# A change to a kernel

A Trainium2 kernel in raw Bass. Each change is traced through the code before it is run; then its result is given, and at the end why.

## The inputs

From the reference program:

~~~python
kernel_name = 'mk_cond_resid_d4_seqx_r4_20ee24'
~~~

The reference program's inputs, by name, type and shape:

~~~text
x: float32 [4, 512, 512]
cond_2048: float32 [4, 512]
L0_cond_W_emb: float32 [512, 1024]
L0_cond_b_emb: float32 [1024]
L0_cond_g_norm: float32 [512]
L0_cond_W_qkv: float32 [512, 1536]
L0_cond_g_q: float32 [32]
L0_cond_g_k: float32 [32]
L0_cond_W_out: float32 [512, 512]
L1_cond_W_ih: float32 [512, 1536]
L1_cond_W_hh: float32 [512, 1536]
L1_cond_b_ih: float32 [1536]
L1_cond_b_hh: float32 [1536]
L3_cond_b: float32 [512]
~~~

## The kernel

This version passes the check below. Parts that the changes do not touch are left out, as marked.

~~~python
import concourse.bass as bass
from concourse import mybir
from contextlib import ExitStack
F32 = mybir.dt.float32
ALU = mybir.AluOpType
ACT = mybir.ActivationFunctionType
AX = mybir.AxisListType
B, T, D, HEADS = 4, 512, 512, 16
P = 128
C = D // P
NG = 4
DH = D // HEADS
TAPS = B
PAD = TAPS - 1
TP = T + PAD
TB = T // P
NI = C * B
EPS = 1e-6
R_COND, R_GN, R_B3, R_BES, R_BEH, R_BI, R_BH, R_GQ, R_GK = 0, 4, 5, 6, 7, 8, 11, 14, 15
class Queue:
    def __init__(self, sem):
        self.sem, self.items, self.at, self.dmas = sem, [], {}, []
    def add(self, name, waits, fn, dmas=1):
        assert name not in self.at, name
        self.items.append((name, waits, fn))
        self.at[name] = len(self.items)
        self.dmas.append(dmas)
    def run(self, eng, passes, apart=None):
        if isinstance(self.sem, list):
            for sem, n in zip(self.sem, self.dmas):
                eng.sem_inc(sem, 16 * n)
        else:
            eng.sem_inc(self.sem, len(self.items))
        if passes == 1:
            self.one_pass(eng, 0, apart, alone=True)
        else:
            with eng.Fori(0, passes) as it:
                self.one_pass(eng, it, apart)
    def one_pass(self, eng, it, apart, alone=False):
        passed = {}
        for i, (name, waits, fn) in enumerate(self.items):
            for w in waits:
                q, other, before = w if len(w) == 3 else (*w, False)
# ... lines 44 to 48 left out
                else:
# ... lines 50 to 54 left out
                    sem, value = q.sem, it * total + (total + n)
                eng.wait_ge(sem, value)
                if apart is not None:
                    eng.sem_inc(apart, 1)
            done = fn(eng, it)
            if isinstance(self.sem, list):
                for d in done:
                    d.then_inc(self.sem[i], 16)
                assert len(done) == self.dmas[i]
            else:
                done.then_inc(self.sem, 1)
def regroup(src, dst):
    return (src.rearrange("p (g c j) -> p c g j", g=NG, c=C), dst.rearrange("p (c g j) -> p c g j", g=NG, c=C))
def load_rows(eng, dst, src):
    rows = src.rearrange("(g c j) n -> g j c n", g=NG, c=C)
    return [eng.dma_start(dst[32 * g:32 * g + 32], rows[g]) for g in range(NG)]
def build(nc, x, cond, W_emb, b_emb, g_norm, W_qkv, g_q, g_k, W_out, W_ih, W_hh, b_ih, b_hh, b3, out):
    with ExitStack() as ctx:
        def sb(name, shape):
            return ctx.enter_context(nc.sbuf_tensor(name, shape, F32))
        def sem(name):
            return ctx.enter_context(nc.semaphore(name))
        bank = [ctx.enter_context(nc.psum_tensor(f"bank{i}", [P, 512], F32)) for i in range(8)]
        whh = sb("whh", [P, C, 3 * D])
        seq = sb("seq", [P, NI, TP])
        ident = sb("ident", [P, P])
        vecT = sb("vecT", [P, C, 32])
        bias_g = sb("bias_g", [P, 3, C])
        tap = sb("tap", [P, TAPS, NI, 2])
        b3x = sb("b3x", [P, NI, 2])
        arena = sb("arena", [P, 48 * (T + 1)])
        arena2 = sb("arena2", [P, NI * TP])
        gi = arena[:].rearrange("p (t i) -> p t i", i=48)
        seq2 = arena2[:].rearrange("p (i t) -> p i t", i=NI)
        wih = arena2[:, 0:C * 3 * D].rearrange("p (c n) -> p c n", c=C)
        at = [0]
        def take(n):
            at[0] += n
            assert at[0] <= 48 * T
            return arena[:, at[0] - n:at[0]]
        wqkv = take(C * 3 * D).rearrange("p (c n) -> p c n", c=C)
# ... lines 96 to 109 left out
        NP = 8
# ... lines 111 to 120 left out
        seq5 = seq[:].rearrange("p (h b c) t -> p h b c t", h=2, b=B)
        def seq_at(c, b):
            return seq5[:, c // 2, bass.ds(b, 1), c % 2, PAD:TP]
        NS, QK, SS, OB = 3, 5, 6, 7
        OBANK = [1, 4, 6, 5]
        LAG = 3
        NM = HEADS * TB
        MC = NG * TB
        wq = wqkv.rearrange("p k (s c n) -> p k s c n", s=3, c=C)
        wo = wout.rearrange("p k (c n) -> p k c n", c=C)
        def phase(name, batches, attend, prepare):
# ... lines 132 to 134 left out
            first = batches[0]
            def following(b):
                return b + (first + 1)
            def own(b):
                return b + first
            def load_x():
                qs_.add("x", [(qa, "xp3", True), (qa, "sq3", True)],
                        lambda e, b: [e.dma_start(x_nat, xv[bass.ds(following(b), 1)].rearrange("a p t n -> p (a t) n"))])
            def scale_now():
                qv.add("cur", [(qv, f"mod{C - 1}")], lambda e, b: e.tensor_copy(
                    cur, modT[:].rearrange("p s c b -> p (s c) b")[:, :, bass.ds(following(b), 1)]
                    .rearrange("p (s c) b -> p s (c b)", s=2)))
# ... lines 147 to 152 left out
            def group(t):
                def copy(e, b):
                    src, dst = regroup(x_nat[:, t, :], xp[:, t, :])
                    return e.activation(dst, src, ACT.Copy)
                qa.add(f"xp{t}", [(qs_, "x"), (qg, "o23", True)], copy)
            def transposes(e, dst, c):
                for t in range(TB):
                    last = e.transpose(dst[:, 128 * t:128 * t + 128], xp[:, t, 128 * c:128 * c + 128], ident[:])
                return last
# ... lines 162 to 167 left out
            def scale_x(t):
                qv.add(f"xn{t}", [(qa, "rsx"), (qp, "tx3")],
                       lambda e, b: e.tensor_scalar(xp[:, t, :], xp[:, t, :], rsx[:, t:t + 1], None, ALU.mult))
# ... lines 171 to 185 left out
            def tiles_done(c):
                return (qp, f"S{MC * (c - 2) + MC - 1}") if c >= 2 else (
                    (qp, f"S{NM - 1}", True) if c else (qp, f"S{3 * MC - 1}"))
            def pbank(s):
                return QK if attend or s == 0 else OB
# ... lines 191 to 221 left out
            def mask(c, g):
                qg.add(f"qm{c}{g}", [(qv, f"qn{c}"), (qv, f"maskn{NG - 1}"), tiles_done(c)],
                       lambda e, b: e.tensor_scalar(qm[:, c % 2, g, :], qn, maskn[:, g:g + 1], 1.0,
                                                    ALU.mult, ALU.mult))
            def before(q, name, m, n):
                return (q, f"{name}{m - n}") if m >= n else (q, f"{name}{NM + m - n}", True)
            def slot(m):
                return slice(m % NP, m % NP + 1)
            def products(m):
                c, g, t = m // MC, m // TB % NG, m % TB
                free = (qa, f"e{m - NS}") if m >= NS else (qv, "o10", True) if m == 1 else (qa, f"e{NM - 1}", True)
                qp.add(f"S{m}", [(qg, f"qm{c}3", c == 0), (qv, f"kn{c}", c == 0), free],
                       lambda e, b: e.matmul(bank[m % NS][:], qm[:, c % 2, g, 128 * t:128 * t + 128], kT[:, c % 2, :],
                                             start=True, stop=True))
                qv.add(f"mn{m}", [(qp, f"S{m}"), before(qa, "e", m, NP)],
                       lambda e, b: e.tensor_reduce(mn[:, slot(m)], bank[m % NS][:], AX.X, ALU.min))
# ... lines 238 to 263 left out
            def values(c):
# ... lines 265 to 273 left out
                qa.add(f"oe{c}", [(qp, f"pv{c}"), (qv, "o13", True)],
                       lambda e, b: e.activation(oT[:, c, :], bank[OB][:], ACT.Copy))
            def oproj(c, chunks):
                def products(e, b):
                    for k in chunks:
                        last = e.matmul(bank[OBANK[c]][:], wo[:, k, c], oT[:, k, :], start=k == 0, stop=k == C - 1)
                    return last
                return products
            def project_o_early(c):
                prior = ((qa, f"e{NM - 1}"), (qv, f"p{NM - 1}"))[c]
                qp.add(f"op{c}early", [(qa, "oe2"), prior], oproj(c, range(C - 1)))
            def project_o(c):
                prior = [[], [], [(qa, "kl0"), (qa, "kl3")], [(qv, "kn0"), (qv, "kn3")]][c]
                qp.add(f"op{c}", [(qa, "oe3")] + prior, oproj(c, range(C - 1 if c < 2 else 0, C)))
                tmp = xp[:, c, :]
                qv.add(f"o1{c}", [(qp, f"op{c}"), (qg, f"o2{c}", True)],
                       lambda e, b: e.tensor_tensor(tmp, bank[OBANK[c]][:], oT[:, c, :], ALU.add))
                qg.add(f"o2{c}", [(qv, f"o1{c}"), (qa, f"xr{c}", True)],
                       lambda e, b: e.tensor_tensor(seq_at(c, own(b)), seq_at(c, own(b)),
                                                    tmp.rearrange("p (a t) -> p a t", a=1), ALU.add))
# ... lines 294 to 310 left out
            def load_weights():
                qs_.add("wqkv", [], lambda e, b: load_rows(e, whh[:], W_qkv), NG)
                qs_.add("wout", [], lambda e, b: load_rows(e, v_nat, W_out), NG)
# ... lines 314 to 328 left out
            def modulation():
# ... lines 330 to 344 left out
                for c in range(C):
                    qv.add(f"mod{c}", [(qv, f"scale{c}")], lambda e, b, c=c: e.tensor_scalar(
                        modT[:, 0, c, :], modT[:, 0, c, :], vecT[:, c, R_GN:R_GN + 1], None, ALU.mult))
            def regroup_all(name, src, dst, queues, waits, order):
                for i in order:
                    a, d = regroup(src[:, i * D:i * D + D], dst[:, i * D:i * D + D])
                    if queues[i % len(queues)] is qa:
                        qa.add(f"{name}{i}", waits, lambda e, b, a=a, d=d: e.activation(d, a, ACT.Copy))
                    else:
                        qv.add(f"{name}{i}", waits, lambda e, b, a=a, d=d: e.tensor_copy(d, a))
            def flat(v):
                return v.rearrange("p c n -> p (c n)")
            def spread_vectors():
                for q in range(2):
                    qv.add(f"bias{q}", [(qv, "vecT")], lambda e, b, q=q: e.tensor_tensor(
                        bias_g[:, q, :], vecT[:, :, R_BI + q], vecT[:, :, R_BH + q], ALU.add))
# ... lines 361 to 441 left out
            if attend and not prepare:
                qs_.add("wih", [(qp, "k3")], lambda e, b: load_rows(e, wqkv, W_ih), NG)
                regroup_all("ih", flat(wqkv), flat(wih), (qa, qv), [(qs_, "wih"), (qp, "pv3")], range(3 * C))
            if attend:
# ... lines 446 to 448 left out
            with nc.Block() as block:
                @block.sync
                def _(e):
                    if attend and prepare:
                        for d in load_rows(e, whh[:], W_hh):
                            d.then_inc(s_whh, 16)
                    qs_.run(e, passes)
                    if not prepare:
                        e.wait_ge(s_whh, NG * 16)
                @block.scalar
                def _(e):
                    e.preload_act_table_set("natural_log_exp_and_others")
                    qw.run(e, passes)
                    qa.run(e, passes)
                @block.vector
                def _(e):
                    qv.run(e, passes)
                @block.gpsimd
                def _(e):
                    qg.run(e, passes, apart=s_apart)
                @block.tensor
                def _(e):
                    qp.run(e, passes)
# ... lines 472 to 474 left out
        phase("most", list(range(B - 1)), attend=True, prepare=True)
        phase("last", [B - 1], attend=True, prepare=False)
        ga, gv, gp = Queue(sem("gi_act")), Queue(sem("gi_dve")), Queue(sem("gi_pe"))
        wi = wih.rearrange("p k (q c n) -> p k q c n", q=3, c=C)
        gi6 = arena[:, 0:48 * T].rearrange("p (t q h b c) -> p t q h b c", q=3, h=2, b=B, c=2)
        for i in range(3 * C):
            q, c = i // C, i % C
            def prod(e, b, i=i, q=q, c=c):
                for k in range(C):
                    last = e.matmul(bank[i % 6][:], wi[:, k, q, c], seq_at(k, b), start=k == 0, stop=k == C - 1)
                return last
            qe = (ga, gv)[i % 2]
            gp.add(f"g{i}", [(qe, f"g{i - 6}") if i >= 6 else (qe, f"g{i + 6}", True)], prod)
            dst = gi6[:, :, q, c // 2, :, c % 2]
            if i % 2 == 0:
                ga.add(f"g{i}", [(gp, f"g{i}")], lambda e, b, i=i, q=q, c=c, dst=dst: e.activation(
                    dst[:, :, bass.ds(b, 1)], bank[i % 6][:].rearrange("p (t a) -> p t a", a=1), ACT.Identity,
                    bias=bias_g[:, q, c:c + 1]))
            else:
                gv.add(f"g{i}", [(gp, f"g{i}")], lambda e, b, i=i, q=q, c=c, dst=dst: e.tensor_scalar(
                    dst[:, :, bass.ds(b, 1)], bank[i % 6][:].rearrange("p (t a) -> p t a", a=1),
                    bias_g[:, q, c:c + 1], None, ALU.add))
        with nc.Block() as block:
            @block.tensor
            def _(e):
                gp.run(e, B)
            @block.scalar
            def _(e):
                ga.run(e, B)
            @block.vector
            def _(e):
                gv.run(e, B)
        used = [0]
        prob_flat = prob[:].rearrange("p a t -> p (a t)")
        def tile(shape):
            n = 1
            for d in shape[1:]:
                n *= d
            used[0] += n
            assert used[0] <= NP * T
            v = prob_flat[:, used[0] - n:used[0]]
            return v if len(shape) == 2 else v.rearrange("p (a b) -> p a b", a=shape[1])
        hb = tile([P, 2, 4 * NI])
        tr_rz = tile([P, 2, P])
        s_rz_ = tile([P, 2 * NI])
        gin = tile([P, 2, 2 * NI])
        r_d0 = tile([P, 3 * NI])
        n_d1 = tile([P, 2, 3 * 64])
        scA = tile([P, 3 * NI])
        m_d0 = tile([P, 4 * NI])
        z_d1 = tile([P, 4 * NI])
        prd = tile([P, 2, TAPS * NI * 2])
        st = {n: sem(n) for n in ("s_clear", "s_h", "s_rz", "s_n", "s_tr", "s_sum", "s_sig", "s_pre", "s_gi",
                                  "s_tanh", "s_x3", "s_pool")}
        RZ, BN = ((0, 0), (1, 2)), (3, 4)
        N_CLEAR = 23
        def every(ap, n):
            return ap.rearrange("p (i s) -> p i s", s=n)
        def of_half(tile_, h, w):
            return tile_[:, w * h:w * h + w]
        OB0, NOB, NNAT = 5, 3, 6
        POOL_OPS = 9
# ... lines 537 to 541 left out
        def out_turn(e):
            for i, (t, b) in enumerate(units):
                if b == 0:
                    e.wait_ge(st["s_pool"], POOL_OPS * (P // 2) * (t + 1))
                if i >= NOB:
                    e.wait_ge(s_nat[(i - NOB) % 2], (i - NOB) // 2 + 1)
                for c in range(C):
                    last = e.transpose(
                        bank[OB0 + i % NOB][:].rearrange("p (g c j) -> p g c j", g=NG, c=C)[:, :, c, :],
                        seq5[:, c // 2, b, c % 2, P * t:P * t + P], ident[:])
                last.then_inc(s_turned, 1)
        def out_copy(e, odd, copy):
            for i in range(odd, len(units), 2):
                if i >= NNAT:
                    e.wait_ge(s_store[i % NNAT], 16 * (i // NNAT))
                e.wait_ge(s_turned, i + 1)
                copy(nat[:, i % NNAT, :], bank[OB0 + i % NOB][:]).then_inc(s_nat[odd], 1)
        def out_store(e):
            for i, (t, b) in enumerate(units):
                e.wait_ge(s_nat[i % 2], i // 2 + 1)
                e.dma_start(out[b, P * t:P * t + P, :], nat[:, i % NNAT, :]).then_inc(s_store[i % NNAT], 16)
            for i in range(NNAT):
                e.wait_ge(s_store[i], 16 * len(range(i, len(units), NNAT)))
        with nc.Block() as block:
            @block.sync
            def _(e):
                out_store(e)
            @block.vector
            def _(e):
                c = st["s_clear"]
                for v in (r_d0[:], m_d0[:], n_d1[:], bank[0][:, 0:P], bank[1][:, 0:P], bank[2][:, 0:P],
                          bank[3][:, 0:64], bank[4][:, 0:64], seq2[:, :, 0:PAD], gi[:, T, :]):
                    e.memset(v, 0.0).then_inc(c, 1)
                e.memset(z_d1[:], -1.0).then_inc(c, 1)
                e.wait_ge(c, 11)
                e.memset(every(z_d1[:], 4)[:, :, 0], 0.0).then_inc(c, 1)
                e.memset(every(r_d0[:], 3)[:, :, 1], 1.0).then_inc(c, 1)
                for h in range(2):
                    for b in range(B):
                        e.tensor_copy(n_d1[:, h, 6 * b:6 * b + 6].rearrange("p (i s) -> p i s", s=3)[:, :, 1],
                                      vecT[:, 2 * h:2 * h + 2, R_BH + 2]).then_inc(c, 1)
                for h in range(2):
                    src = vecT[:, 2 * h:2 * h + 2, 0:B].rearrange("p c b -> p b c")
                    dst = [of_half(v, h, 2 * NI).rearrange("p (b c s) -> p b c s", b=B, c=2)
                           for v in (hb[:, 0, :], m_d0)]
                    e.tensor_copy(dst[0][:, :, :, 3], src)
                    e.tensor_copy(dst[1][:, :, :, 2], src).then_inc(c, 1)
                e.wait_ge(c, N_CLEAR)
                with e.Fori(0, T // 2) as it:
                    for u in range(2):
                        t = it * 2 + u
                        t1 = e.snap(t + 1)
                        half = (e.snap(2 * t + 1), e.snap(2 * t + 2))
                        turned = [e.snap(4 * t + i) for i in (1, 2, 3, 4)]
                        h4 = e.snap(2 * t + 4)
                        now = e.snap(t + PAD)
                        def turn_rz(h):
                            e.wait_ge(st["s_rz"], half[h])
                            e.transpose(tr_rz[:, h, :].rearrange("p (q i c) -> p q c i", c=2, q=2),
                                        bank[RZ[h][u]][:, 0:P].rearrange("p (q c i) -> p q c i", q=2, c=2)
                                        ).then_inc(st["s_tr"], 1)
                        def add_input(h):
                            e.wait_ge(st["s_tr"], turned[(0, 2)[h]])
                            e.tensor_tensor(of_half(s_rz_, h, NI).rearrange("p (q i) -> p q i", q=2),
                                            tr_rz[:, h, :].rearrange("p (q i) -> p q i", q=2)[:, :, 0:8],
                                            gin[:, u, :].rearrange("p (q h i) -> p h q i", q=2, h=2)[:, h],
                                            ALU.add).then_inc(st["s_sum"], 1)
                        def turn_n(h):
                            e.wait_ge(st["s_n"], half[h])
                            e.transpose(n_d1[:, h, :].rearrange("p (i c s) -> p c i s", c=2, s=3)[:, :, :, 0],
                                        bank[BN[h]][:, 0:64].rearrange("p (c i) -> p c i", c=2)
                                        ).then_inc(st["s_tr"], 1)
                        def scan_a(h):
                            e.wait_ge(st["s_tr"], turned[(1, 3)[h]])
                            e.wait_ge(st["s_sig"], half[h])
                            e.tensor_tensor_scan(of_half(scA, h, 24), of_half(r_d0, h, 24), n_d1[:, h, 0:24], 0.0,
                                                 ALU.mult, ALU.add).then_inc(st["s_pre"], 1)
                        def scan_b(h):
                            e.wait_ge(st["s_tanh"], half[h])
                            e.tensor_tensor_scan(of_half(hb[:, 1 - u, :], h, 2 * NI), of_half(m_d0, h, 2 * NI),
                                                 of_half(z_d1, h, 2 * NI), 0.0, ALU.subtract, ALU.mult
                                                 ).then_inc(st["s_h"], 1)
                        turn_rz(0)
                        e.wait_ge(st["s_gi"], t1)
                        add_input(0)
                        turn_n(0)
                        scan_a(0)
                        turn_rz(1)
                        scan_b(0)
                        add_input(1)
                        turn_n(1)
                        scan_a(1)
                        scan_b(1)
                        e.wait_ge(st["s_h"], h4)
                        e.tensor_tensor(seq[:, :, bass.ds(now, 1)], seq[:, :, bass.ds(now, 1)],
                                        every(hb[:, 1 - u, :], 4)[:, :, 3:4], ALU.add).then_inc(st["s_x3"], 1)
                out_copy(e, 1, lambda d, s: e.tensor_copy(d, s))
            @block.scalar
            def _(e):
                e.wait_ge(st["s_clear"], N_CLEAR)
                e.preload_act_table_set("sigmoid_and_others")
                n_in = n_d1[:, :, 0:24].rearrange("p h (i s) -> p h i s", s=3)[:, :, :, 2]
                e.sem_inc(st["s_h"], 2)
                def bring(t, u):
                    e.activation(gin[:, u:u + 1, :], gi[:, bass.ds(t, 1), 0:2 * NI], ACT.Copy)
                    e.activation(n_in, gi[:, bass.ds(t, 1), 2 * NI:3 * NI].rearrange("p a (h i) -> p (a h) i", h=2),
                                 ACT.Copy).then_inc(st["s_gi"], 1)
                bring(0, 0)
                with e.Fori(0, T // 2) as it:
                    for u in range(2):
                        t = it * 2 + u
                        half = (e.snap(2 * t + 1), e.snap(2 * t + 2))
                        h4, following = e.snap(2 * t + 4), e.snap(t + 1)
                        for h in range(2):
                            e.wait_ge(st["s_sum"], half[h])
                            e.activation(every(of_half(r_d0, h, 24), 3)[:, :, 2], of_half(s_rz_, h, NI)[:, 0:8],
                                         ACT.Sigmoid).then_inc(st["s_sig"], 1)
                            e.activation(every(of_half(z_d1, h, 2 * NI), 4)[:, :, 2], of_half(s_rz_, h, NI)[:, 8:16],
                                         ACT.Sigmoid)
                            e.wait_ge(st["s_pre"], half[h])
                            pre = every(of_half(scA, h, 24), 3)[:, :, 2:3]
                            dst = of_half(m_d0, h, 2 * NI).rearrange("p (i a s) -> p i a s", a=2, s=2)
                            e.activation(dst[:, :, :, 1], pre.broadcast_to([P, 8, 2]), ACT.Tanh, scale=-1.0
                                         ).then_inc(st["s_tanh"], 1)
                        bring(following, 1 - u)
                        e.wait_ge(st["s_h"], h4)
                        e.activation(every(m_d0[:], 4)[:, :, 2], every(hb[:, 1 - u, :], 4)[:, :, 3], ACT.Copy)
                out_copy(e, 0, lambda d, s: e.activation(d, s, ACT.Copy))
            @block.tensor
            def _(e):
                e.wait_ge(st["s_clear"], N_CLEAR)
                wv = whh[:].rearrange("p c (q G n) -> p c q G n", q=3, G=NG)
                with e.Fori(0, T // 2) as it:
                    for u in range(2):
                        t = it * 2 + u
                        half = (e.snap(2 * t + 1), e.snap(2 * t + 2))
                        hv = hb[:, u, :].rearrange("p (h b c s) -> p h b c s", h=2, c=2, s=4)
                        def products(dst, gates, h, chunks):
                            n = (gates.stop - gates.start) * 64
                            for k in chunks:
                                for G in range(NG):
                                    last = e.matmul(bank[dst][32 * G:32 * G + B, 0:n], hv[:, k // 2, :, k % 2, 3],
                                                    wv[:, k, gates, G, 64 * h:64 * h + 64],
                                                    start=k == 0, stop=k == C - 1)
                            return last
                        rz, n = slice(0, 2), slice(2, 3)
                        e.wait_ge(st["s_h"], half[0])
                        products(RZ[0][u], rz, 0, (0, 1))
                        products(BN[0], n, 0, (0, 1))
                        products(RZ[1][u], rz, 1, (0,))
                        e.wait_ge(st["s_h"], half[1])
                        products(RZ[0][u], rz, 0, (2, 3)).then_inc(st["s_rz"], 1)
                        products(BN[0], n, 0, (2, 3)).then_inc(st["s_n"], 1)
                        products(RZ[1][u], rz, 1, (1, 2, 3)).then_inc(st["s_rz"], 1)
                        products(BN[1], n, 1, range(C)).then_inc(st["s_n"], 1)
                out_turn(e)
            @block.gpsimd
            def _(e):
                e.wait_ge(st["s_clear"], N_CLEAR)
                s = st["s_pool"]
                def wait(sem_, n):
                    e.wait_ge(sem_, n)
                    e.sem_inc(s_apart, 1)
                with e.Fori(0, T // 2) as it:
                    t = e.snap(it * 2)
                    t3 = e.snap(it * 2 + PAD)
                    wait(st["s_x3"], it * 2 + 2)
                    def conv(src, n):
                        for k in range(TAPS):
                            w = 2 * NI
                            last = e.tensor_tensor(prd[:, 0, w * k:w * k + w].rearrange("p (i s) -> p i s", s=2),
                                                   tap[:, k], src[:, :, bass.ds(t + k, 2)], ALU.mult)
                        last.then_inc(s, 1)
                        wait(s, it * POOL_OPS + n)
                        e.tensor_tensor(prd[:, 1, 0:64], prd[:, 0, 0:64], prd[:, 0, 64:128], ALU.add).then_inc(s, 1)
                        wait(s, it * POOL_OPS + n + 1)
                        e.tensor_tensor(prd[:, 1, 64:96], prd[:, 1, 0:32], prd[:, 1, 32:64], ALU.add).then_inc(s, 1)
                        wait(s, it * POOL_OPS + n + 2)
                    part = prd[:, 1, 64:96].rearrange("p (i s) -> p i s", s=2)
                    conv(seq, 1)
                    e.tensor_tensor(seq2[:, :, bass.ds(t3, 2)], seq[:, :, bass.ds(t3, 2)], part, ALU.add).then_inc(s, 1)
                    wait(s, it * POOL_OPS + 4)
                    conv(seq2, 5)
                    e.tensor_tensor(prd[:, 1, 96:128].rearrange("p (i s) -> p i s", s=2), part, b3x[:], ALU.add).then_inc(s, 1)
                    wait(s, it * POOL_OPS + 8)
                    e.tensor_tensor(seq[:, :, bass.ds(t, 2)], seq2[:, :, bass.ds(t3, 2)],
                                    prd[:, 1, 96:128].rearrange("p (i s) -> p i s", s=2), ALU.add).then_inc(s, 1)
                    wait(s, it * POOL_OPS + 9)
_INS = ['x', 'cond_2048', 'L0_cond_W_emb', 'L0_cond_b_emb', 'L0_cond_g_norm', 'L0_cond_W_qkv', 'L0_cond_g_q',
        'L0_cond_g_k', 'L0_cond_W_out', 'L1_cond_W_ih', 'L1_cond_W_hh', 'L1_cond_b_ih', 'L1_cond_b_hh', 'L3_cond_b']
def kernel(**inputs):
# ... lines 733 to 737 left out
    for name in _INS:
        a = np.ascontiguousarray(inputs[name])
        arrays[f"in_{name}"] = a
        args.append(nc.dram_tensor(f"in_{name}", a.shape, mybir.dt.from_np(a.dtype), kind="ExternalInput").ap())
    args.append(nc.dram_tensor("out_0", (B, T, D), F32, kind="ExternalOutput").ap())
# ... lines 743 to 746 left out
~~~

## The check

Each version is built for the chip and then run in the instruction-level simulator with its race detector on. The run must end, and the outputs must be finite and agree with the reference within bounds. A version can fail by a data race, a semaphore race, a deadlock, NaN or inf, wrong values, a read of memory that it has not written, or a refusal by the build. The simulator fills memory that was never written with NaN and refuses most reads of bytes that still belong to an earlier tile.

## Change 1, to the kernel above

~~~diff
--- before.py
+++ after.py
@@ -441,7 +441,6 @@
                     f(*args)
             if attend and not prepare:
                 qs_.add("wih", [(qp, "k3")], lambda e, b: load_rows(e, wqkv, W_ih), NG)
-                regroup_all("ih", flat(wqkv), flat(wih), (qa, qv), [(qs_, "wih"), (qp, "pv3")], range(3 * C))
             if attend:
                 for c in range(C):
                     project_o(c)
@@ -455,6 +454,7 @@
                     qs_.run(e, passes)
                     if not prepare:
                         e.wait_ge(s_whh, NG * 16)
+                        e.wait_ge(qs_.sem[qs_.at["wih"] - 1], 2 * NG * 16)
                 @block.scalar
                 def _(e):
                     e.preload_act_table_set("natural_log_exp_and_others")
@@ -474,36 +474,88 @@
         phase("first", [-1], attend=False, prepare=True)
         phase("most", list(range(B - 1)), attend=True, prepare=True)
         phase("last", [B - 1], attend=True, prepare=False)
-        ga, gv, gp = Queue(sem("gi_act")), Queue(sem("gi_dve")), Queue(sem("gi_pe"))
-        wi = wih.rearrange("p k (q c n) -> p k q c n", q=3, c=C)
-        gi6 = arena[:, 0:48 * T].rearrange("p (t q h b c) -> p t q h b c", q=3, h=2, b=B, c=2)
-        for i in range(3 * C):
-            q, c = i // C, i % C
-            def prod(e, b, i=i, q=q, c=c):
-                for k in range(C):
-                    last = e.matmul(bank[i % 6][:], wi[:, k, q, c], seq_at(k, b), start=k == 0, stop=k == C - 1)
-                return last
-            qe = (ga, gv)[i % 2]
-            gp.add(f"g{i}", [(qe, f"g{i - 6}") if i >= 6 else (qe, f"g{i + 6}", True)], prod)
-            dst = gi6[:, :, q, c // 2, :, c % 2]
-            if i % 2 == 0:
-                ga.add(f"g{i}", [(gp, f"g{i}")], lambda e, b, i=i, q=q, c=c, dst=dst: e.activation(
-                    dst[:, :, bass.ds(b, 1)], bank[i % 6][:].rearrange("p (t a) -> p t a", a=1), ACT.Identity,
-                    bias=bias_g[:, q, c:c + 1]))
-            else:
-                gv.add(f"g{i}", [(gp, f"g{i}")], lambda e, b, i=i, q=q, c=c, dst=dst: e.tensor_scalar(
-                    dst[:, :, bass.ds(b, 1)], bank[i % 6][:].rearrange("p (t a) -> p t a", a=1),
-                    bias_g[:, q, c:c + 1], None, ALU.add))
+        SLOT, RING, HALF = 384, 16, 8
+        w_ih = wqkv
+        gi_n = arena[:, 6144:6144 + (T + 1) * NI].rearrange("p (t i) -> p t i", i=NI)
+        stg = arena[:, 14352:14352 + 2 * NG * SLOT].rearrange("p (s g n) -> p s g n", s=2, g=NG)
+        bias_rz = arena[:, 17424:17424 + 2 * D].rearrange("p (q n) -> p q n", q=2)
+        ring = arena[:, 18448:18448 + RING * SLOT].rearrange("p (s n) -> p s n", s=RING)
+        bias_hh = arena2[:, 0:2 * D].rearrange("p (q n) -> p q n", q=2)
+        w_n = arena2[:, 2 * D:2 * D + C * D].rearrange("p (k n) -> p k n", k=C)
+        gi_d = nc.dram_tensor("gi_d", (B, T, NG, SLOT), F32).ap()
+        gi_units = [(t, b) for t in range(TB) for b in range(B)]
+        g_bias, g_sum = sem("g_bias"), sem("g_sum")
+        g_rz, g_n = sem("g_rz"), sem("g_n")
+        g_add, g_act, g_wn = sem("g_add"), sem("g_act"), sem("g_wn")
+        g_store = [sem("g_store0"), sem("g_store1")]
+        NB = 3
+        def broadcast(v):
+            return v.rearrange("(a n) -> a n", a=1).broadcast_to([P, v.shape[0]])
         with nc.Block() as block:
+            @block.sync
+            def _(e):
+                e.dma_start(bias_rz.rearrange("p q n -> p (q n)"), broadcast(b_ih[0:2 * D])).then_inc(g_bias, 16)
+                e.dma_start(bias_hh.rearrange("p q n -> p (q n)"), broadcast(b_hh[0:2 * D])).then_inc(g_bias, 16)
+                for i in range(2):
+                    for g in range(NG):
+                        e.dma_start(stg[:, i, g, 0:256].rearrange("p (h a n) -> p h a n", h=2, a=2)[:, :, 1, :],
+                                    broadcast(b_hh[2 * D + P * g:2 * D + P * g + P]).rearrange("p (h n) -> p h n", h=2)
+                                    ).then_inc(g_bias, 16)
+                for i, (t, b) in enumerate(gi_units):
+                    e.wait_ge(g_add, 2 * i + 2)
+                    e.dma_start(gi_d[b, P * t:P * t + P].rearrange("t g n -> t (g n)"),
+                                stg[:, i % 2].rearrange("p g n -> p (g n)")).then_inc(g_store[i % 2], 16)
+                for i in range(2):
+                    e.wait_ge(g_store[i], 16 * len(range(i, len(gi_units), 2)))
             @block.tensor
             def _(e):
-                gp.run(e, B)
+                for i, (t, b) in enumerate(gi_units):
+                    rows = slice(PAD + P * t, PAD + P * t + P)
+                    for q in range(2):
+                        u = 2 * i + q
+                        if u >= NB:
+                            e.wait_ge(g_add, u - NB + 1)
+                        for k in range(C):
+                            last = e.matmul(bank[u % NB][:], seq5[:, k // 2, b, k % 2, rows], w_ih[:, k, q * D:q * D + D],
+                                            start=k == 0, stop=k == C - 1)
+                        last.then_inc(g_rz, 1)
+                    c, u = b, i
+                    if u >= NB:
+                        e.wait_ge(g_act, u - NB + 1)
+                    if u == 0:
+                        e.wait_ge(g_wn, C)
+                    for k in range(C):
+                        last = e.matmul(bank[NB + u % NB][:], w_n[:, k, P * c:P * c + P], seq5[:, k // 2, :, k % 2, rows],
+                                        start=k == 0, stop=k == C - 1)
+                    last.then_inc(g_n, 1)
+            @block.vector
+            def _(e):
+                e.wait_ge(g_bias, 16 * (2 + 2 * NG))
+                e.tensor_tensor(bias_rz, bias_rz, bias_hh, ALU.add).then_inc(g_sum, 1)
+                e.memset(ring.rearrange("p s n -> p (s n)"), 0.0)
+                e.memset(gi_n[:, T, :], 0.0)
+                e.wait_ge(g_sum, 1)
+                for i, (t, b) in enumerate(gi_units):
+                    if i >= 2:
+                        e.wait_ge(g_store[i % 2], 16 * (i // 2))
+                    for q in range(2):
+                        u = 2 * i + q
+                        dst = (stg[:, i % 2, :, 0:256].rearrange("p g (h a n) -> p g h a n", h=2, a=2)[:, :, :, 0, :],
+                               stg[:, i % 2, :, 256:SLOT].rearrange("p g (h n) -> p g h n", h=2))[q]
+                        e.wait_ge(g_rz, u + 1)
+                        e.tensor_tensor(dst, bank[u % NB][:].rearrange("p (g h n) -> p g h n", g=NG, h=2),
+                                        bias_rz[:, q, :].rearrange("p (g h n) -> p g h n", g=NG, h=2), ALU.add
+                                        ).then_inc(g_add, 1)
             @block.scalar
             def _(e):
-                ga.run(e, B)
-            @block.vector
-            def _(e):
-                gv.run(e, B)
+                for k in range(C):
+                    src, dst = regroup(w_ih[:, k, 2 * D:3 * D], w_n[:, k])
+                    e.activation(dst, src, ACT.Copy).then_inc(g_wn, 1)
+                for i, (t, c) in enumerate(gi_units):
+                    e.wait_ge(g_n, i + 1)
+                    dst = gi_n[:, P * t:P * t + P, :].rearrange("p t (h b c) -> p h c b t", h=2, b=B)[:, c // 2, c % 2]
+                    e.activation(dst, bank[NB + i % NB][:].rearrange("p (b t) -> p b t", b=B), ACT.Identity,
+                                 bias=bias_g[:, 2, c:c + 1]).then_inc(g_act, 1)
         used = [0]
         prob_flat = prob[:].rearrange("p a t -> p (a t)")
         def tile(shape):
@@ -513,26 +565,28 @@
             used[0] += n
             assert used[0] <= NP * T
             v = prob_flat[:, used[0] - n:used[0]]
-            return v if len(shape) == 2 else v.rearrange("p (a b) -> p a b", a=shape[1])
-        hb = tile([P, 2, 4 * NI])
-        tr_rz = tile([P, 2, P])
-        s_rz_ = tile([P, 2 * NI])
-        gin = tile([P, 2, 2 * NI])
-        r_d0 = tile([P, 3 * NI])
-        n_d1 = tile([P, 2, 3 * 64])
-        scA = tile([P, 3 * NI])
-        m_d0 = tile([P, 4 * NI])
-        z_d1 = tile([P, 4 * NI])
+            if len(shape) == 2:
+                return v
+            if len(shape) == 3:
+                return v.rearrange("p (a b) -> p a b", a=shape[1])
+            return v.rearrange("p (a b c) -> p a b c", a=shape[1], b=shape[2])
+        HW, NH = 36, NI // 2
+        hb = tile([P, 2, 2, HW])
+        trn = tile([P, 2, 2, P])
+        trz = tile([P, 2, 64])
+        r_d0 = tile([P, 2, 2 * NH])
+        pre = tile([P, 2, 2 * NH])
+        z_d1 = tile([P, 2, 4 * NH])
+        zero = tile([P, P])
         prd = tile([P, 2, TAPS * NI * 2])
-        st = {n: sem(n) for n in ("s_clear", "s_h", "s_rz", "s_n", "s_tr", "s_sum", "s_sig", "s_pre", "s_gi",
-                                  "s_tanh", "s_x3", "s_pool")}
-        RZ, BN = ((0, 0), (1, 2)), (3, 4)
-        N_CLEAR = 23
-        def every(ap, n):
-            return ap.rearrange("p (i s) -> p i s", s=n)
-        def of_half(tile_, h, w):
-            return tile_[:, w * h:w * h + w]
-        OB0, NOB, NNAT = 5, 3, 6
+        st = {n: sem(n) for n in ("s_clear", "s_open", "s_h", "s_rn", "s_z", "s_tr", "s_sig", "s_pre",
+                                  "s_tanh", "s_seed_rn", "s_seed_z", "s_x3", "s_pool")}
+        s_ring = [sem("s_ring0"), sem("s_ring1")]
+        RN, RZ = (0, 1), (2, 3)
+        N_CLEAR = 9
+        def h_of(u, h):
+            return hb[:, u, h, 0:4 * NH].rearrange("p (i s) -> p i s", s=4)[:, :, 3]
+        OB0, NOB, NNAT = 4, 4, 6
         POOL_OPS = 9
         nat = arena[:, 0:NNAT * D].rearrange("p (i n) -> p i n", i=NNAT)
         units = [(i // B, i % B) for i in range(TB * B)]
@@ -562,138 +616,165 @@
                 e.dma_start(out[b, P * t:P * t + P, :], nat[:, i % NNAT, :]).then_inc(s_store[i % NNAT], 16)
             for i in range(NNAT):
                 e.wait_ge(s_store[i], 16 * len(range(i, len(units), NNAT)))
+        def load_ring(e, half, first):
+            for g in range(NG):
+                e.dma_start(ring[32 * g:32 * g + B, HALF * half:HALF * half + HALF, :],
+                            gi_d[:, bass.ds(first, HALF), g, :]).then_inc(s_ring[half], 16)
         with nc.Block() as block:
             @block.sync
             def _(e):
+                for half in range(2):
+                    load_ring(e, half, HALF * half)
+                with e.Fori(1, T // RING) as it:
+                    for half in range(2):
+                        e.wait_ge(st["s_seed_z"], it * (2 * RING) + 2 * HALF * (half - 1))
+                        load_ring(e, half, it * RING + HALF * half)
+                e.wait_ge(st["s_seed_z"], 2 * T)
+                e.sem_inc(s_ring[0], 16 * NG)
                 out_store(e)
             @block.vector
             def _(e):
                 c = st["s_clear"]
-                for v in (r_d0[:], m_d0[:], n_d1[:], bank[0][:, 0:P], bank[1][:, 0:P], bank[2][:, 0:P],
-                          bank[3][:, 0:64], bank[4][:, 0:64], seq2[:, :, 0:PAD], gi[:, T, :]):
+                for v in (hb.rearrange("p u h w -> p (u h w)"), r_d0, zero, seq2[:, :, 0:PAD],
+                          trn.rearrange("p h q w -> p (h q w)")):
                     e.memset(v, 0.0).then_inc(c, 1)
-                e.memset(z_d1[:], -1.0).then_inc(c, 1)
-                e.wait_ge(c, 11)
-                e.memset(every(z_d1[:], 4)[:, :, 0], 0.0).then_inc(c, 1)
-                e.memset(every(r_d0[:], 3)[:, :, 1], 1.0).then_inc(c, 1)
+                e.memset(z_d1, -1.0).then_inc(c, 1)
+                e.wait_ge(c, 6)
+                e.memset(z_d1.rearrange("p h (i s) -> p (h i) s", s=4)[:, :, 0], 0.0).then_inc(c, 1)
                 for h in range(2):
-                    for b in range(B):
-                        e.tensor_copy(n_d1[:, h, 6 * b:6 * b + 6].rearrange("p (i s) -> p i s", s=3)[:, :, 1],
-                                      vecT[:, 2 * h:2 * h + 2, R_BH + 2]).then_inc(c, 1)
-                for h in range(2):
-                    src = vecT[:, 2 * h:2 * h + 2, 0:B].rearrange("p c b -> p b c")
-                    dst = [of_half(v, h, 2 * NI).rearrange("p (b c s) -> p b c s", b=B, c=2)
-                           for v in (hb[:, 0, :], m_d0)]
-                    e.tensor_copy(dst[0][:, :, :, 3], src)
-                    e.tensor_copy(dst[1][:, :, :, 2], src).then_inc(c, 1)
+                    e.tensor_copy(h_of(0, h).rearrange("p (b c) -> p b c", b=B),
+                                  vecT[:, 2 * h:2 * h + 2, 0:B].rearrange("p c b -> p b c")).then_inc(c, 1)
                 e.wait_ge(c, N_CLEAR)
+                e.sem_inc(st["s_h"], 2)
                 with e.Fori(0, T // 2) as it:
                     for u in range(2):
                         t = it * 2 + u
-                        t1 = e.snap(t + 1)
                         half = (e.snap(2 * t + 1), e.snap(2 * t + 2))
-                        turned = [e.snap(4 * t + i) for i in (1, 2, 3, 4)]
                         h4 = e.snap(2 * t + 4)
                         now = e.snap(t + PAD)
-                        def turn_rz(h):
-                            e.wait_ge(st["s_rz"], half[h])
-                            e.transpose(tr_rz[:, h, :].rearrange("p (q i c) -> p q c i", c=2, q=2),
-                                        bank[RZ[h][u]][:, 0:P].rearrange("p (q c i) -> p q c i", q=2, c=2)
+                        def turn_rn(h):
+                            e.wait_ge(st["s_rn"], half[h])
+                            e.transpose(trn[:, h].rearrange("p q (i c s) -> p q c i s", c=2, s=2)[:, :, :, :, 0],
+                                        bank[RN[h]][:, 0:P].rearrange("p (q c i) -> p q c i", q=2, c=2)
                                         ).then_inc(st["s_tr"], 1)
-                        def add_input(h):
-                            e.wait_ge(st["s_tr"], turned[(0, 2)[h]])
-                            e.tensor_tensor(of_half(s_rz_, h, NI).rearrange("p (q i) -> p q i", q=2),
-                                            tr_rz[:, h, :].rearrange("p (q i) -> p q i", q=2)[:, :, 0:8],
-                                            gin[:, u, :].rearrange("p (q h i) -> p h q i", q=2, h=2)[:, h],
-                                            ALU.add).then_inc(st["s_sum"], 1)
-                        def turn_n(h):
-                            e.wait_ge(st["s_n"], half[h])
-                            e.transpose(n_d1[:, h, :].rearrange("p (i c s) -> p c i s", c=2, s=3)[:, :, :, 0],
-                                        bank[BN[h]][:, 0:64].rearrange("p (c i) -> p c i", c=2)
+                        def turn_z(h):
+                            e.wait_ge(st["s_z"], half[h])
+                            e.transpose(trz[:, h].rearrange("p (i c) -> p c i", c=2),
+                                        bank[RZ[h]][:, 0:64].rearrange("p (c i) -> p c i", c=2)
                                         ).then_inc(st["s_tr"], 1)
-                        def scan_a(h):
-                            e.wait_ge(st["s_tr"], turned[(1, 3)[h]])
+                        def scan_n(h):
                             e.wait_ge(st["s_sig"], half[h])
-                            e.tensor_tensor_scan(of_half(scA, h, 24), of_half(r_d0, h, 24), n_d1[:, h, 0:24], 0.0,
+                            e.tensor_tensor_scan(pre[:, h], r_d0[:, h], trn[:, h, 1, 0:2 * NH], 0.0,
                                                  ALU.mult, ALU.add).then_inc(st["s_pre"], 1)
-                        def scan_b(h):
+                        def scan_h(h):
                             e.wait_ge(st["s_tanh"], half[h])
-                            e.tensor_tensor_scan(of_half(hb[:, 1 - u, :], h, 2 * NI), of_half(m_d0, h, 2 * NI),
-                                                 of_half(z_d1, h, 2 * NI), 0.0, ALU.subtract, ALU.mult
-                                                 ).then_inc(st["s_h"], 1)
-                        turn_rz(0)
-                        e.wait_ge(st["s_gi"], t1)
-                        add_input(0)
-                        turn_n(0)
-                        scan_a(0)
-                        turn_rz(1)
-                        scan_b(0)
-                        add_input(1)
-                        turn_n(1)
-                        scan_a(1)
-                        scan_b(1)
+                            e.tensor_tensor_scan(hb[:, 1 - u, h, 0:4 * NH], hb[:, u, h, 1:4 * NH + 1], z_d1[:, h], 0.0,
+                                                 ALU.subtract, ALU.mult).then_inc(st["s_h"], 1)
+                        turn_rn(0)
+                        turn_z(0)
+                        scan_n(0)
+                        turn_rn(1)
+                        scan_h(0)
+                        turn_z(1)
+                        scan_n(1)
+                        scan_h(1)
                         e.wait_ge(st["s_h"], h4)
-                        e.tensor_tensor(seq[:, :, bass.ds(now, 1)], seq[:, :, bass.ds(now, 1)],
-                                        every(hb[:, 1 - u, :], 4)[:, :, 3:4], ALU.add).then_inc(st["s_x3"], 1)
+                        e.tensor_tensor(seq[:, :, bass.ds(now, 1)].rearrange("p (h i) t -> p h (i t)", h=2),
+                                        seq[:, :, bass.ds(now, 1)].rearrange("p (h i) t -> p h (i t)", h=2),
+                                        hb[:, 1 - u, :, 0:4 * NH].rearrange("p h (i s) -> p h i s", s=4)[:, :, :, 3],
+                                        ALU.add).then_inc(st["s_x3"], 1)
                 out_copy(e, 1, lambda d, s: e.tensor_copy(d, s))
             @block.scalar
             def _(e):
                 e.wait_ge(st["s_clear"], N_CLEAR)
                 e.preload_act_table_set("sigmoid_and_others")
-                n_in = n_d1[:, :, 0:24].rearrange("p h (i s) -> p h i s", s=3)[:, :, :, 2]
-                e.sem_inc(st["s_h"], 2)
-                def bring(t, u):
-                    e.activation(gin[:, u:u + 1, :], gi[:, bass.ds(t, 1), 0:2 * NI], ACT.Copy)
-                    e.activation(n_in, gi[:, bass.ds(t, 1), 2 * NI:3 * NI].rearrange("p a (h i) -> p (a h) i", h=2),
-                                 ACT.Copy).then_inc(st["s_gi"], 1)
-                bring(0, 0)
-                with e.Fori(0, T // 2) as it:
-                    for u in range(2):
-                        t = it * 2 + u
+                n_in = trn[:, :, 1, 0:2 * NH].rearrange("p h (i s) -> p h i s", s=2)[:, :, :, 1]
+                def bring(t):
+                    e.activation(n_in, gi_n[:, bass.ds(t, 1), :].rearrange("p a (h i) -> p (a h) i", h=2), ACT.Copy)
+                def seed_rn(h, s):
+                    e.activation(bank[RN[h]][:, 0:P], ring[:, s, P * h:P * h + P], ACT.Copy).then_inc(st["s_seed_rn"], 1)
+                def seed_z(h, s):
+                    e.activation(bank[RZ[h]][:, 0:64], ring[:, s, 256 + 64 * h:256 + 64 * h + 64], ACT.Copy
+                                 ).then_inc(st["s_seed_z"], 1)
+                e.wait_ge(st["s_open"], 1)
+                e.wait_ge(s_ring[0], 16 * NG)
+                for h in range(2):
+                    seed_rn(h, 0)
+                for h in range(2):
+                    seed_z(h, 0)
+                bring(0)
+                with e.Fori(0, T // RING) as it:
+                    for v in range(RING):
+                        u = v % 2
+                        t = it * RING + v
+                        s = (v + 1) % RING
                         half = (e.snap(2 * t + 1), e.snap(2 * t + 2))
-                        h4, following = e.snap(2 * t + 4), e.snap(t + 1)
-                        for h in range(2):
-                            e.wait_ge(st["s_sum"], half[h])
-                            e.activation(every(of_half(r_d0, h, 24), 3)[:, :, 2], of_half(s_rz_, h, NI)[:, 0:8],
+                        turned = [e.snap(4 * t + i) for i in (1, 2, 3, 4)]
+                        following = e.snap(t + 1)
+                        def reset(h):
+                            e.wait_ge(st["s_tr"], turned[2 * h])
+                            e.activation(r_d0[:, h].rearrange("p (i s) -> p i s", s=2)[:, :, 1],
+                                         trn[:, h, 0, 0:2 * NH].rearrange("p (i s) -> p i s", s=2)[:, :, 0],
                                          ACT.Sigmoid).then_inc(st["s_sig"], 1)
-                            e.activation(every(of_half(z_d1, h, 2 * NI), 4)[:, :, 2], of_half(s_rz_, h, NI)[:, 8:16],
+                        def update(h):
+                            e.wait_ge(st["s_tr"], turned[2 * h + 1])
+                            e.activation(z_d1[:, h].rearrange("p (i s) -> p i s", s=4)[:, :, 2], trz[:, h, 0:NH],
                                          ACT.Sigmoid)
+                        def minus_n(h):
                             e.wait_ge(st["s_pre"], half[h])
-                            pre = every(of_half(scA, h, 24), 3)[:, :, 2:3]
-                            dst = of_half(m_d0, h, 2 * NI).rearrange("p (i a s) -> p i a s", a=2, s=2)
-                            e.activation(dst[:, :, :, 1], pre.broadcast_to([P, 8, 2]), ACT.Tanh, scale=-1.0
-                                         ).then_inc(st["s_tanh"], 1)
-                        bring(following, 1 - u)
-                        e.wait_ge(st["s_h"], h4)
-                        e.activation(every(m_d0[:], 4)[:, :, 2], every(hb[:, 1 - u, :], 4)[:, :, 3], ACT.Copy)
+                            e.activation(hb[:, u, h, 2:2 + 4 * NH].rearrange("p (i a s) -> p i a s", a=2, s=2)[:, :, :, 0],
+                                         pre[:, h].rearrange("p (i s) -> p i s", s=2)[:, :, 1:2].broadcast_to([P, NH, 2]),
+                                         ACT.Tanh, scale=-1.0).then_inc(st["s_tanh"], 1)
+                        if s % HALF == 0:
+                            e.wait_ge(s_ring[s // HALF], (it + (1 if s else 2)) * (16 * NG))
+                        reset(0)
+                        seed_rn(0, s)
+                        update(0)
+                        minus_n(0)
+                        reset(1)
+                        seed_rn(1, s)
+                        update(1)
+                        minus_n(1)
+                        seed_z(0, s)
+                        seed_z(1, s)
+                        bring(following)
                 out_copy(e, 0, lambda d, s: e.activation(d, s, ACT.Copy))
             @block.tensor
             def _(e):
                 e.wait_ge(st["s_clear"], N_CLEAR)
+                for b in RN + RZ:
+                    for G in range(NG):
+                        last = e.matmul(bank[b][32 * G:32 * G + B, 0:P], zero[:, 0:B], zero, start=True, stop=True)
+                last.then_inc(st["s_open"], 1)
                 wv = whh[:].rearrange("p c (q G n) -> p c q G n", q=3, G=NG)
                 with e.Fori(0, T // 2) as it:
                     for u in range(2):
                         t = it * 2 + u
                         half = (e.snap(2 * t + 1), e.snap(2 * t + 2))
-                        hv = hb[:, u, :].rearrange("p (h b c s) -> p h b c s", h=2, c=2, s=4)
-                        def products(dst, gates, h, chunks):
-                            n = (gates.stop - gates.start) * 64
-                            for k in chunks:
+                        def products(dst, gates, h, k2):
+                            n = len(range(3)[gates]) * 64
+                            for k in (2 * k2, 2 * k2 + 1):
+                                hv = h_of(u, k // 2).rearrange("p (b c) -> p b c", c=2)[:, :, k % 2]
                                 for G in range(NG):
-                                    last = e.matmul(bank[dst][32 * G:32 * G + B, 0:n], hv[:, k // 2, :, k % 2, 3],
+                                    last = e.matmul(bank[dst[h]][32 * G:32 * G + B, 0:n], hv,
                                                     wv[:, k, gates, G, 64 * h:64 * h + 64],
-                                                    start=k == 0, stop=k == C - 1)
+                                                    start=False, stop=k2 == 1 and k == C - 1, skip_group_check=True)
                             return last
-                        rz, n = slice(0, 2), slice(2, 3)
+                        rn, z = slice(0, 3, 2), slice(1, 2)
+                        e.wait_ge(st["s_seed_rn"], half[0])
                         e.wait_ge(st["s_h"], half[0])
-                        products(RZ[0][u], rz, 0, (0, 1))
-                        products(BN[0], n, 0, (0, 1))
-                        products(RZ[1][u], rz, 1, (0,))
+                        products(RN, rn, 0, 0)
+                        e.wait_ge(st["s_seed_rn"], half[1])
+                        products(RN, rn, 1, 0)
                         e.wait_ge(st["s_h"], half[1])
-                        products(RZ[0][u], rz, 0, (2, 3)).then_inc(st["s_rz"], 1)
-                        products(BN[0], n, 0, (2, 3)).then_inc(st["s_n"], 1)
-                        products(RZ[1][u], rz, 1, (1, 2, 3)).then_inc(st["s_rz"], 1)
-                        products(BN[1], n, 1, range(C)).then_inc(st["s_n"], 1)
+                        products(RN, rn, 0, 1).then_inc(st["s_rn"], 1)
+                        e.wait_ge(st["s_seed_z"], half[0])
+                        products(RZ, z, 0, 0)
+                        products(RZ, z, 0, 1).then_inc(st["s_z"], 1)
+                        products(RN, rn, 1, 1).then_inc(st["s_rn"], 1)
+                        e.wait_ge(st["s_seed_z"], half[1])
+                        products(RZ, z, 1, 0)
+                        products(RZ, z, 1, 1).then_inc(st["s_z"], 1)
                 out_turn(e)
             @block.gpsimd
             def _(e):
~~~

### Trace

1. Hunks in order.
 - Last phase: drops the twelve `ih` regroups (qa/qv, arena2) and adds a sync wait on the `wih` semaphore.
 - gi block: rewritten. r and z are computed time-major into `stg`, then stored to DRAM `gi_d`. n goes to `gi_n`. Banks 0-2 and 3-5, semaphores `g_*`.
 - Tiles: new `hb`, `trn`, `trz`, `r_d0`, `pre`, `z_d1`, `zero`. RN is banks 0,1 and RZ is banks 2,3. OB0 and NOB become 4. N_CLEAR is 9.
 - Recurrence: sync streams `ring`, scalar seeds PSUM, tensor accumulates with `start=False`, vector transposes and scans.

2. Removed block. No printed wait names `ih*`. The new wait is `2 * NG * 16` = 128. `run` pre-adds `16 * n` = 64 and four DMAs add 64 more, so only full arrival meets it. Is `w_ih` correct without regrouping? r and z use natural columns (g, c, j), as `whh` does in `(q G n)`. n uses `w_n`, regrouped on scalar, with `g_wn` reaching C = 4 before the first use.

3. Space in arena (24624 words). `w_ih` 0-6144; `gi_n` 513*16 = 8208, to 14352; `stg` 3072, to 17424; `bias_rz` 1024, to 18448; `ring` 6144, to 24592. These are disjoint and fit. In arena2, `bias_hh` ends at 1024 and `w_n` at 3072, of 8240. Tiles: 144+512+128+32+32+64+128+256 = 1296 of 4096.

4. Does a Block end order engine work? In the passing version `gp` g0 reads `seq` written by gpsimd `o2*` in the preceding Block, with no wait on it. That version passes a race detector, so the boundary orders engine instructions. The unsignalled `ring` and `gi_n[:, T]` memsets are covered likewise. The DMA stores are waited for explicitly: 8 per slot, 128 each.

5. gi counters. The bias wait is 16*(2+8) = 160, matching ten DMAs. Bank u%3: u=3 waits g_add 1, so u=0 was consumed; u=31 waits 29. n banks: u=3 waits g_act 1; u=15 waits 13. Store i=0 waits g_add 2; i=15 waits 32. Reuse of `stg` at i=2 waits 16, at i=15 waits 112 = seven stores. The DMA-filled n biases in `stg` are not overwritten, because vector writes only a=0 and columns 256 up. Vector's `dst` for q=0 has strides 384, 128, 1: three free dimensions, and the only PSUM input is the bank.

6. Is the n layout right? Bank (b t) is written to `gi_n` at h=c//2, c%2, for b and t, i order (h b c). `bring` splits it as (h i), matching `seq5`. Row 512, read at the last step, was set to zero.

7. Clear count: five memsets, z_d1 the sixth, wait 6, z_d1 zeros the seventh, two copies make 9. `s_h` then gets 2. At t=0 tensor wants 1 and 2; at t=511 it wants 1023 and 1024, which step 510 supplies.

8. Does a `start=False` matmul add to the scalar seed? The Trainium skill's PSUM page says ScalarE writes neither set nor clear the bits, and a matmul adds where they are set. The openers write zeros with `start=True` at partitions 32G..32G+3, columns 0:128, of banks 0-3. That sets those columns' bits, and each later group uses the same partitions and columns 0:128 or 0:64. Scalar waits `s_open`, incremented by the last opener; that skill's TensorE page has matmuls completing in order. No later matmul with `start=True` touches banks 0-3, as output uses 4-7. The nonzero-seed warning is met by bits already set. Seeds cover all 128 partitions, so no unwritten PSUM is transposed.

9. Arithmetic. r_d0 is (0, r) and trn n is (hn, gi_n), so the scan gives hn, then r*hn + gi_n. b_hh for n is in the seed's a=1 part. The scan over `hb[1:33]` sees (position 1, -n at 2, h at 3, -n at 4) against (0, -1, z, -1). It yields 0, n, z(h-n), n+z(h-n), landing at output position 3. `minus_n` writes 4i+2 and 4i+4, the last being 32, inside 36. The transposed order is b*4+c*2+s, so the first 16 entries are the batch values. `slice(0, 3, 2)` picks r and n, matching seed order r, n per half.

10. Recurrence order. Vector's s_tr order is rn0, z0, rn1, z1 = 4t+1..4t+4, as scalar indexes `turned`. Tensor's stages need `s_seed_rn` 2t+1 and 2t+2; the initial seeds give 2 and each step adds 2. Cycle test at t=0: RN0, RZ0 and RN1 need only initial seeds and h. Vector finishes rn0 and z0, scalar does reset and update, scan_n(0) gives s_pre, then -n; rn1 precedes scan_h(0), so reset(1) proceeds. There is no cycle.

11. Reuse hazards. seed_rn(h) follows reset(h), which waits for that bank's turn; seed_z follows both updates; tensor waits for each seed. So no two engines meet in a bank. `bring` follows minus_n(1), hence scan_n(1). scan_n at t+1 waits on the reset that trails `bring` on scalar, whose queue is strict FIFO. Does scan_h at t+1 overwrite `hb[u]` under tensor's reads? It is reached only through s_rn of t+1, after step t's matmuls. The new -n writes in `hb[u]` are at even positions, while matmuls and the seq add read position 3 of each four.

12. Ring. it=1, half 0 waits s_seed_z 16: steps 0..7 are seeded, slots 0..7 free, and each seed_z trails its seed_rn. Half 1 waits 32. Scalar at it=0, v=7 wants s_ring[1] 64; v=15 wants s_ring[0] 128, loaded after 16. Middle, it=15, v=15: 17*64, matching the initial load plus loads 1..16. Last, it=31, v=15 wants 33*64: 32 loads give 32*64, and sync adds 64 after s_seed_z 1024. Seeds reach 1024 after v=14, so it does not hang. Could that increment stand in for a missing DMA? Scalar already waited for 32*64 before step 496's seed, so all loads had landed. Earlier generations cannot mix, since each reload follows consumption of the previous one.

13. Output: i=4 waits s_nat[0] 1, whose copy freed bank 4. `nat` sits over dead `w_ih`. The seq add merges `(i t)` with a unit dynamic dimension, as passing `scale_now` does.

14. Builder questions: scalar's sixteen-step body makes 112 `snap` values, and the total semaphore count rises. Whether either runs out cannot be formed from the printed lines. The stepped gate slice is likewise a builder matter.

15. Every printed wait has its supplier and the values agree. The riskiest access is the matmul accumulating onto scalar-written PSUM; the openers' `start=True` with `e.wait_ge(st["s_open"], 1)` closes it. The forecast is a pass, with builder resources as the main remaining doubt.

Verdict before the run: it passes the check (chance of passing: 77 in 100).

### Result

The version passed the check. It also gave the right result on a Trainium2 chip.

## Why change 1 passed

A near version failed with a data race:

~~~text
RaceCondition: Single-core race (core 0)
READ(arena) without proper synchronization with prior op WRITE(arena) that updates last_load0 to 80, but this READ only waited on last_load0 >= 0. The prior op is SDMA packets on HWDGE queue of SP (qSPDynamicHW) engines 0,1,2,3,4,5,6,7,8,9,10,11,12,13,14,15 (#38 on engine 0).
Prior Instruction I-3555 :  SP DMACopy wait:S[last_pe]>=248 out=[dt.float32@arena_set:[[24624, 32], [1536, 4], [1, 1536]]] in=[dt.float32@in_L1_cond_W_ih_set:[[1536, 32], [49152, 4], [1, 1536]]] queue=qSPDynamicHW mode=Copy oob_is_err=True cce_op=AluOpType.bypass single_packet=False ant_dge_precooked=True  update:S[last_load0]+=16
[cut]
~~~

From that version to this one:

~~~diff
--- before.py
+++ after.py
@@ -455,4 +455,5 @@
                     if not prepare:
                         e.wait_ge(s_whh, NG * 16)
+                        e.wait_ge(qs_.sem[qs_.at["wih"] - 1], 2 * NG * 16)
                 @block.scalar
                 def _(e):
@@ -629,4 +630,5 @@
                         e.wait_ge(st["s_seed_z"], it * (2 * RING) + 2 * HALF * (half - 1))
                         load_ring(e, half, it * RING + HALF * half)
+                e.wait_ge(st["s_seed_z"], 2 * T)
                 e.sem_inc(s_ring[0], 16 * NG)
                 out_store(e)
~~~

The easiest place to break is the arrival of `W_ih`. The removed `regroup_all("ih", ...)` carried the wait `(qs_, "wih")`. In the passing kernel, that wait separated the load from every later read. Now `w_ih = wqkv` is read directly in the next Block, by the r and z matmuls and by the scalar copies into `w_n`. Neither read waits on the load.

The near version's message shows the consequence. The write is the SP DMA from `in_L1_cond_W_ih` into `arena`, 4 x 1536 = 6144 elements per partition, and it raises `last_load0` to 80. The queue's own 64 plus the first DMA's 16 gives that 80. The reader had waited only for 0. The reading instruction is cut from the message; it is likely one of those matmuls or copies.

The line that repairs this is `e.wait_ge(qs_.sem[qs_.at["wih"] - 1], 2 * NG * 16)`. It holds the sync engine to 64 + 4 x 16 = 128, so all four DMAs have landed before the Block ends. The other added line, the wait on `s_seed_z`, sits in the later recurrence Block and holds back the extra `s_ring[0]` increment; it does not act on `last_load0`, so it is not the repair of this message.

The deciding rule is in the Trainium skill's DMA page: only the full completion count says that a DMA's data has landed. The message shows that ending the Block did not supply this wait.

The trace in hindsight. The forecast was right. Step 2 decided it: 64 pre-added plus 64 from four DMAs meets 128 only on full arrival, which is the order the near version lacked. The trace gave the count but did not say that the removed regroups had held this wait.

Step 4 rests partly on left-out lines, since "with no wait on it" cannot be checked against the end of the phase Block.

The result settles step 14's doubts: the 112 `snap` values (7 x 16), the semaphore total and the stepped gate slice all built. The chip run settles step 8's accumulation onto scalar-written seeds for this kernel.

To carry over. When a change removes the only consumer that waited for a DMA of the sync engine and reads the loaded buffer in a later Block, check that some engine still waits for the full completion count, any pre-added amount included, before that Block, or that each reading engine waits for it before its read.
